# A change to a kernel

A Trainium2 kernel in raw Bass. Each change is traced through the code before it is run; then its result is given, and at the end why.

## The inputs

From the reference program:

~~~python
kernel_name = 'mk_flamingo_gated_d1_seqx_r4_20d72e'
~~~

The reference program's inputs, by name, type and shape:

~~~text
x: float32 [8, 512, 256]
ctx_1024: float32 [8, 64, 256]
mask_Bx1xSxS2_if1: int32 [8, 1, 512, 64]
g_xattn: float32 [1]
g_ffn: float32 [1]
L0_xattn_Wq: float32 [256, 256]
L0_xattn_bq: float32 [256]
L0_xattn_Wo: float32 [256, 256]
L0_xattn_bo: float32 [256]
L0_ffn_kernel: bfloat16 [256, 256]
L0_ffn_input_scale: float32 [1]
L0_ffn_kernel_scale: float32 [1]
L0_ffn_bias: bfloat16 [256]
~~~

## The kernel

This version passes the check below. Parts that the changes do not touch are left out, as marked.

~~~python
from contextlib import ExitStack
import numpy as np
import concourse.bass as bass
from concourse import mybir
ALU = mybir.AluOpType
ACT = mybir.ActivationFunctionType
AX_X = mybir.AxisListType.X
F32 = mybir.dt.float32
F32R = mybir.dt.float32r
BF16 = mybir.dt.bfloat16
FP8 = mybir.dt.float8e4
I32 = mybir.dt.int32
P = 128
MASKED = -(2.0 ** 100)
EPS = 1e-5
FP8_MAX = 240.0
def constants(D, H, KEYS):
# ... lines 18 to 20 left out
    ident = np.eye(P, dtype=np.float32)
    own_head = (row[:, None] // DK == np.arange(P // DK)[None, :]).astype(np.float32)
    own_half = ((np.arange(D)[None, :] // DK) % 2 == row[:, None] // KEYS).astype(np.float32)
    den = np.zeros((P, 2, 2, 2, 8), np.float32)
# ... lines 25 to 29 left out
    shift = np.zeros((P, pairs, 2, KEYS), np.float32)
# ... lines 31 to 37 left out
def build(nc, x, mask, mask_t, ctx_t, ctx_v, wq_t, bq_col, bq_row, wo_t, bo_row, gates, w_ffn, s_in, s_k, bias_row,
          const_f32, const_b16, out):
    B, S, D = x.shape
    KEYS = mask.shape[2]
    H = 16
    DK = D // H
    TILES = S // P
    HALVES = D // P
    HPH = P // DK
    GROUPS = 4
    SHIFT_ROWS = KEYS + 2 * H
# ... lines 49 to 53 left out
    assert (S, D, KEYS, DK, HALVES) == (512, 256, 64, 16, 2) and B % 2 == 0
    with ExitStack() as ctx:
        def sb(name, shape, dt=F32):
            return ctx.enter_context(nc.sbuf_tensor(name, shape, dt))
        def sem(name):
            return ctx.enter_context(nc.semaphore(name))
        cf = sb("cf", [P, P + HPH + D + 64 + 2])
        ident = cf[:, 0:P]
# ... lines 62 to 68 left out
        ones_b = cb[:, 9 * P:10 * P]
# ... lines 70 to 73 left out
        wo_hi = sb("wo_hi", [P, HALVES, D], F32R)
        wo_lo = sb("wo_lo", [P, HALVES, D], F32R)
# ... lines 76 to 90 left out
        ctxT = sb("ctxT", [P, HALVES, B * KEYS])
        kT = sb("kT", [P, HALVES, B * KEYS])
        kT_hi = sb("kT_hi", [P, HALVES, B * KEYS], F32R)
        kT_lo = sb("kT_lo", [P, HALVES, B * KEYS], F32R)
        k_stack = sb("k_stack", [STACK, HALVES, PAIRS_PER_HALF, B * KEYS], F32R)
        minus_half = sb("minus_half", [P, TILES])
        x_all = sb("x_all", [P, B, TILES, D])
        mask_i = [sb(f"mask_i{p}", [P, TILES, KEYS], I32) for p in range(2)]
        mask_ti = [sb(f"mask_ti{p}", [KEYS, S], I32) for p in range(2)]
        ctx2 = [sb(f"ctx2{p}", [P, HALVES, P]) for p in range(2)]
        stats = sb("stats", [P, TILES, 6])
        mv = sb("mv", [P, TILES, 2])
        vare = sb("vare", [P, TILES])
        rstd = sb("rstd", [P, TILES])
        z = sb("z", [P, TILES, D])
        z_hi = sb("z_hi", [P, HALVES, S], F32R)
        z_lo = sb("z_lo", [P, HALVES, S], F32R)
        flag = sb("flag", [P, S], BF16)
        qf = sb("qf", [P, HALVES, S])
# ... lines 110 to 112 left out
        k_hi = sb("k_hi", [P, HALVES, HPH, KEYS], F32R)
        k_pairs = [sb(f"k_pairs{p}", [STACK, HALVES * PAIRS_PER_HALF, 2, KEYS], F32R) for p in range(2)]
        v_blk = [sb(f"v_blk{p}", [P, D]) for p in range(2)]
        mbias = sb("mbias", [P, TILES, KEYS], BF16)
        shift = [sb(f"shift{p}", [SHIFT_ROWS, S], BF16) for p in range(2)]
        negmax = sb("negmax", [P, TILES, H])
        negmax_b = sb("negmax_b", [P, TILES, 2, H], BF16)
        probs = sb("probs", [P, 2 * GROUPS, S])
        pv = [sb(f"pv{p}", [P, HALVES, S]) for p in range(2)]
        den = sb("den", [P, S])
        rden = sb("rden", [P, TILES * H])
        rden_x = sb("rden_x", [P, TILES, HALVES, P])
        att = sb("att", [P, HALVES, S])
        att_hi = sb("att_hi", [P, HALVES, S], F32R)
        att_lo = sb("att_lo", [P, HALVES, S], F32R)
        wf_f, wf_c = (att[:, m].rearrange("p (k d) -> p k d", k=HALVES) for m in range(2))
        wf_e = pv[1][:, 0].rearrange("p (k d) -> p k d", k=HALVES)
        stats2 = sb("stats2", [P, TILES, 6])
        mv2 = sb("mv2", [P, TILES, 2])
        vare2 = sb("vare2", [P, TILES])
        rstd2 = sb("rstd2", [P, TILES])
        u = sb("u", [P, TILES, D], BF16)
        u8 = sb("u8", [P, HALVES, S], FP8)
        y = sb("y", [P, TILES, D], BF16)
        yb = sb("yb", [P, TILES, D], BF16)
        score = [ctx.enter_context(nc.psum_tensor(f"score{s}", [P, 2 * S], F32)) for s in range(2)]
        pv_ps = ctx.enter_context(nc.psum_tensor("pv_ps", [P, S], F32))
        den_ps = ctx.enter_context(nc.psum_tensor("den_ps", [P, S], F32))
        front_ps = ctx.enter_context(nc.psum_tensor("front_ps", [P, S], F32))
        rear_ps = ctx.enter_context(nc.psum_tensor("rear_ps", [P, S], F32))
# ... lines 143 to 148 stand in the diff
        c_loaded = sem("c_loaded")
        w_loaded = sem("w_loaded")
        x_loaded = [sem(f"x_loaded{b}") for b in range(2)]
        x_rest_loaded = sem("x_rest_loaded")
        m_loaded = [sem(f"m_loaded{p}") for p in range(2)]
# ... lines 154 to 170 left out
        stats_done = sem("stats_done")
        mv_done = sem("mv_done")
        vare_done = sem("vare_done")
        rstd_done = sem("rstd_done")
        z_ready = sem("z_ready")
# ... lines 176 to 179 left out
        mt_ready = sem("mt_ready")
        masked_counted = sem("masked_counted")
        flag_ready = sem("flag_ready")
# ... lines 183 to 195 left out
        shift_ready = sem("shift_ready")
# ... lines 197 to 200 left out
        den_copied = sem("den_copied")
        dent_done = sem("dent_done")
        rden_ready = sem("rden_ready")
        rdenx_ready = sem("rdenx_ready")
        rdent_done = sem("rdent_done")
        att_ready = sem("att_ready")
        atthi_ready = sem("atthi_ready")
        attlo_ready = sem("attlo_ready")
        wo_done = sem("wo_done")
        x1_ready = sem("x1_ready")
        stats2_done = sem("stats2_done")
        mv2_done = sem("mv2_done")
        vare2_done = sem("vare2_done")
        rstd2_done = sem("rstd2_done")
        u_ready = sem("u_ready")
        ut_done = sem("ut_done")
        u8_ready = sem("u8_ready")
        y_done = sem("y_done")
        y_ready = sem("y_ready")
        yb_ready = sem("yb_ready")
# ... lines 221 to 224 left out
        def wait(eng, s, n):
            if not (isinstance(n, int) and n <= 0):
                eng.wait_ge(s, n)
        def wait_all(eng, first, *rest):
            rest = [(s, n) for s, n in rest if not (isinstance(n, int) and n <= 0)]
            for _, n in rest:
                if not isinstance(n, int):
# ... lines 232 to 235 left out
        def all_iterations(eng, iteration):
            def plain(i):
                iteration(i, i % 2, ahead=i + 2 < B, front=0 <= i + 1 < B, current=0 <= i < B, rear=0 <= i - 1 < B,
# ... lines 239 to 241 left out
            with eng.Fori(0, (B - 4) // 2) as k:
                for h in range(2):
                    iteration(2 * k + (2 + h), h, ahead=True, front=True, current=True, rear=True, tail=True)
# ... lines 245 to 250 left out
        def _(sp):
# ... lines 252 to 267 left out
            def next_loads(b, k, p):
                wait_all(sp, (c_loaded, 16 * C_LOADS), (m_loaded[p], 48 * k), (mb_ready, b - 1), (mt_ready, b - 1),
                         (v_done, b - 1))
                batch_loads(bass.ds(b, 1), p)
            sp.dma_start(x_all[:, 0], x[0].rearrange("(t p) d -> p t d", p=P)).then_inc(x_loaded[0], 16)
# ... lines 273 to 282 left out
            sp.dma_start(x_all[:, 1], x[1].rearrange("(t p) d -> p t d", p=P)).then_inc(x_loaded[1], 16)
# ... lines 284 to 289 left out
            sp.dma_start(x_all[:, 2:B], x[2:B].rearrange("b (t p) d -> p b t d", p=P)).then_inc(x_rest_loaded, 16)
            def iteration(i, half, h, load):
                stack_q(i + 1)
                if load:
                    next_loads(i + 3, half + 1, h)
# ... lines 295 to 302 left out
            sp.dma_start(out[B - 2].rearrange("(t p) d -> p t d", p=P), x_all[:, B - 2]).then_inc(stored, 16)
            for h in range(2):
                sp.wait_ge(out_ready, 2 * B - 1 + h)
                sp.dma_start(out[B - 1, 2 * h * P:2 * (h + 1) * P].rearrange("(t p) d -> p t d", p=P),
                             x_all[:, B - 1, 2 * h:2 * h + 2]).then_inc(stored, 16)
            sp.wait_ge(stored, 16 * (B + 1))
        @block.gpsimd
        def _(pool):
            pool.memset(minus_half[:], -0.5)
# ... lines 312 to 314 left out
            def mask_bias(f, p):
                wait_all(pool, (half_ready, 1), (m_loaded[p], masks_of(f, p)),
                         (a_done, 4 * f))
                pool.tensor_scalar(mbias[:], mask_i[p][:], 0.0, MASKED, ALU.is_equal, ALU.mult).then_inc(mb_ready, 1)
            def mask_bias_by_key(e, p):
                wait_all(pool, (half_ready, 1), (m_loaded[p], masks_of(e, p)),
                         (b_done, 4 * e - 4))
                pool.tensor_scalar(shift[p][0:KEYS, :], mask_ti[p][:], 0.0, MASKED, ALU.is_equal,
                                   ALU.mult).then_inc(mt_ready, 1)
            def inverse_deviation(b, agg, first, result, first_done, result_done, agg_done, free):
                wait_all(pool, (half_ready, 1), (agg_done, b + 1),
                         (free, b))
                pool.tensor_scalar(first[:], agg[:, :, 1], EPS, None, ALU.add).then_inc(first_done, 1)
                wait(pool, first_done, b + 1)
                pool.tensor_tensor(result[:], first[:], minus_half[:], ALU.pow).then_inc(result_done, 1)
            def block_keys(f):
                if isinstance(f, int) and f == 0:
                    wait(pool, kt_ready, 2)
                wait(pool, a_done, 4 * f)
                shape = (P, HPH, KEYS)
                for m in range(HALVES):
                    ins = pool.tensor_tensor(k_hi[:, m],
                                             kT[:, m, bass.ds(f * KEYS, KEYS)].unsqueeze(1).broadcast_to(shape),
                                             own_head.unsqueeze(2).broadcast_to(shape), ALU.mult)
                ins.then_inc(khi_ready, 1)
            def q_low(f, m):
                wait(pool, qhi_ready, 2 * f + m + 1)
                wait(pool, q_staged, STAGED * f)
                pool.tensor_tensor(q_lo[:, m], qf[:, m], q_hi[:, m].bitcast(F32), ALU.subtract).then_inc(qlo_ready, 1)
            def att_low(r, m):
                wait(pool, atthi_ready, 2 * r + m + 1)
                pool.tensor_tensor(att_lo[:, m], att[:, m], att_hi[:, m].bitcast(F32), ALU.subtract).then_inc(attlo_ready, 1)
# ... lines 347 to 353 left out
                for n, part in enumerate((bo_part[0], bo_part[1], bo_rest)):
                    pool.tensor_copy(bo_rows[32 * n:32 * n + 1], part[32 * n:32 * n + 1]).then_inc(bo_ready, 1)
                    pool.wait_ge(bo_ready, n + 1)
            def iteration(i, pc, ahead, front, current, rear, tail):
                is_first = isinstance(i, int) and i == -2
# ... lines 359 to 364 stand in the diff
                    inverse_deviation(t, mv2, vare2, rstd2, vare2_done, rstd2_done, mv2_done, u_ready)
                if front:
                    block_keys(f)
# ... lines 368 to 377 stand in the diff
                if rear:
                    att_low(r, 0)
                    att_low(r, 1)
            all_iterations(pool, iteration)
# ... lines 382 to 392 stand in the diff
            nc.scalar.activation(wq_hi[:], wq[:], ACT.Copy).then_inc(wqhi_ready, 1)
            act.wait_ge(kt_ready, 2)
            nc.scalar.activation(kT_hi[:], kT[:], ACT.Copy).then_inc(kthi_ready, 1)
            def z_high(f, m):
                wait(act, zt_done, 2 * f + m + 1)
                wait(act, q_done, 2 * f)
                nc.scalar.activation(z_hi[:, m], front_ps[:, :], ACT.Copy).then_inc(zhi_ready, 1)
            def q_high(f, m):
# ... lines 401 to 403 left out
                nc.scalar.activation(q_hi[:, m], qf[:, m], ACT.Copy).then_inc(qhi_ready, 1)
# ... lines 405 to 409 left out
            def key_pairs(f, p):
                if isinstance(f, int) and f == 0:
                    act.wait_ge(k_staged, STAGED)
                wait(act, b_done, 4 * f - 4)
                for h in range(2):
                    ins = nc.scalar.activation(
                        k_pairs[p][:, :, h],
                        k_stack[:, :, :, bass.ds(f * KEYS, KEYS)].rearrange("p m j n -> p (m j) n").bitcast(F32),
                        ACT.Copy, scale=own_in_pair[:, h:h + 1])
                ins.then_inc(kpairs_ready, 1)
            def den_copy(c):
                wait(act, pv_done, 4 * c + 4)
                wait(act, dent_done, c)
                nc.scalar.activation(den[:], den_ps[:, :], ACT.Copy).then_inc(den_copied, 1)
            def spread_reciprocals(r):
                wait(act, rden_ready, r + 1)
                nc.scalar.activation(rden_x[:].rearrange("p t m (h e) -> p (t m h) e", e=DK),
                                     rden[:].unsqueeze(2).broadcast_to((P, TILES * H, DK)),
                                     ACT.Copy).then_inc(rdenx_ready, 1)
            def u_quantise(t):
                wait_all(act, (scales_ready, 1), (ut_done, t + 1))
                nc.scalar.activation(u8[:], rear_b.rearrange("p (m s) -> p m s", m=HALVES), ACT.Copy,
                                     scale=sc[:, 3:4], saturate=False).then_inc(u8_ready, 1)
            def shift_copy(f, p):
                wait(act, nmt_done, f + 1)
                wait(act, b_done, 4 * f - 4)
                nc.scalar.activation(shift[p][KEYS:SHIFT_ROWS, :], front_b[KEYS:SHIFT_ROWS, 0:S],
                                     ACT.Copy).then_inc(shift_ready, 1)
            def pv_copy(c, p, m):
                wait(act, pv_done, 4 * c + 2 * m + 2)
                wait(act, att_ready, 2 * c - 2)
                nc.scalar.activation(pv[p][:, m], pv_ps[:, :], ACT.Copy).then_inc(pv_copied, 1)
            def att_high(r, m):
                wait(act, att_ready, 2 * r + m + 1)
                nc.scalar.activation(att_hi[:, m], att[:, m], ACT.Copy).then_inc(atthi_ready, 1)
            def store(t):
                wait(act, out_ready, 2 * t + 2)
                act.dma_start(out[bass.ds(t, 1)].rearrange("a (n p) d -> p a n d", p=P),
                              x_all[:, bass.ds(t, 1)]).then_inc(stored, 16)
            def y_scale(t, h):
                wait(act, y_done, 2 * t + h + 1)
                nc.scalar.activation(y[:, 2 * h:2 * h + 2], rear_ps[:, :].rearrange("p (a d) -> p a d", a=2), ACT.Copy,
                                     scale=sc[:, 4:5]).then_inc(y_ready, 1)
            def iteration(i, pc, ahead, front, current, rear, tail):
                is_first = isinstance(i, int) and i == -2
# ... lines 455 to 460 stand in the diff
                    act.wait_ge(w_loaded, 16 * W_LOADS)
                    nc.scalar.activation(tgate[:], gate[:], ACT.Tanh).then_inc(tanh_ready, 1)
                    nc.scalar.activation(wo_hi[:], wo[:], ACT.Copy).then_inc(wohi_ready, 1)
                if front:
                    z_high(f, 0)
# ... lines 466 to 468 left out
                if front:
                    z_high(f, 1)
                if rear:
                    spread_reciprocals(r)
# ... lines 473 to 476 left out
                if front:
                    q_high(f, 0)
                if current:
                    pv_copy(c, pc, 0)
# ... lines 481 to 484 left out
                if front:
# ... lines 486 to 488 left out
                if front:
                    key_pairs(f, pf)
                if current:
                    pv_copy(c, pc, 1)
                    den_copy(c)
# ... lines 494 to 509 stand in the diff
                nc.scalar.activation(u8[:, :, 2 * h * P:2 * (h + 1) * P],
                                     last_u[h].rearrange("p (m s) -> p m s", m=HALVES)[:, :, 2 * h * P:2 * (h + 1) * P],
                                     ACT.Copy, scale=sc[:, 3:4], saturate=False).then_inc(u8_ready, 1)
                act.wait_ge(y_done, 2 * B - 1 + h)
                nc.scalar.activation(y[:, 2 * h:2 * h + 2], last_y[h].rearrange("p (a d) -> p a d", a=2), ACT.Copy,
                                     scale=sc[:, 4:5]).then_inc(y_ready, 1)
        @block.vector
        def _(dve):
            def split_projection():
                dve.wait_ge(wqhi_ready, 1)
                nc.vector.tensor_tensor(wq_lo[:], wq[:], wq_hi[:].bitcast(F32), ALU.subtract).then_inc(wqlo_ready, 1)
                for m in range(HALVES):
                    dve.wait_ge(kt_done, m + 1)
                    nc.vector.tensor_scalar(kT[:, m], score[0][:, m * S:(m + 1) * S], bq[:, m:m + 1], None,
                                            ALU.add).then_inc(kt_ready, 1)
# ... lines 525 to 527 left out
            def prepare_scales():
                dve.wait_ge(tanh_ready, 1)
                dve.wait_ge(wohi_ready, 1)
                nc.vector.tensor_tensor(wo_lo[:], wo[:], wo_hi[:].bitcast(F32), ALU.subtract).then_inc(wolo_ready, 1)
                nc.vector.reciprocal(sc[:, 0:2], scale_in[:]).then_inc(wf_step, 1)
                dve.wait_ge(wf_step, 1)
                nc.vector.tensor_scalar(sc[:, 5:6], sc[:, 0:1], sc[:, 0:1], None, ALU.mult).then_inc(wf_step, 1)
                nc.vector.tensor_scalar(sc[:, 8:9], scale_in[:, 0:1], scale_in[:, 1:2], None, ALU.mult)
# ... lines 536 to 538 left out
                nc.vector.tensor_scalar(sc[:, 6:7], sc[:, 2:3], -0.5, 1.0, ALU.mult, ALU.add)
                nc.vector.tensor_scalar(sc[:, 7:8], sc[:, 2:3], 1.0, None, ALU.add).then_inc(wf_step, 1)
                dve.wait_ge(wf_step, 4)
                nc.vector.tensor_scalar(sc[:, 3:4], sc[:, 0:1], sc[:, 6:7], None, ALU.mult)
                nc.vector.tensor_scalar(sc[:, 4:5], sc[:, 8:9], sc[:, 7:8], None, ALU.mult).then_inc(scales_ready, 1)
            def prepare_ffn():
                nc.vector.tensor_scalar(wf_f, wf[:], sc[:, 1:2], None, ALU.mult).then_inc(wf_step, 1)
                dve.wait_ge(wf_step, 5)
                nc.vector.tensor_scalar(wf_c, wf_f, FP8_MAX, -FP8_MAX, ALU.min, ALU.max)
                nc.vector.tensor_scalar(wf_8h[:], wf_f, 0.5, None, ALU.mult, saturate=False).then_inc(wf_step, 1)
                dve.wait_ge(wf_step, 6)
                nc.vector.tensor_copy(wf_8[:], wf_c, saturate=False)
                nc.vector.tensor_scalar(wf_f, wf_8h[:], 2.0, None, ALU.mult).then_inc(wf_step, 1)
# ... lines 552 to 554 left out
                nc.vector.scalar_tensor_tensor(wf_e.rearrange("p a b -> p (a b)"), wf_c.rearrange("p a b -> p (a b)"),
                                               -2.0, wf_f.rearrange("p a b -> p (a b)"), ALU.mult,
                                               ALU.add).then_inc(wf_step, 1)
                dve.wait_ge(wf_step, 9)
                nc.vector.tensor_tensor(wf_q[:], wf_8[:], wf_e, ALU.add).then_inc(wfq_ready, 1)
            def layer_norm_stats(b, st, agg, first_done, second_done):
                for n in range(TILES):
                    ins = nc.vector.bn_stats(st[:, n], x_all[:, bass.ds(b, 1), n].rearrange("p a d -> p (a d)"))
                ins.then_inc(first_done, 1)
                wait_all(dve, (x_loaded[0], 16), (first_done, b + 1))
                for n in range(TILES):
                    ins = nc.vector.bn_aggr(agg[:, n], st[:, n])
                ins.then_inc(second_done, 1)
            def first_stats(e):
                if isinstance(e, int) and e < 2:
# ... lines 570 to 572 left out
                layer_norm_stats(e, stats, mv, stats_done, mv_done)
            def first_norm(e):
                wait(dve, rstd_done, e + 1)
                wait(dve, zt_done, 2 * e)
                for n in range(TILES):
# ... lines 578 to 586 stand in the diff
                wait(dve, q_done, 2 * f)
                nc.vector.tensor_tensor(z_lo[:, m], front_ps[:, :], z_hi[:, m].bitcast(F32),
                                        ALU.subtract).then_inc(zlo_ready, 1)
            def q_float(f, m):
                wait(dve, q_done, 2 * f + m + 1)
                wait(dve, flag_ready, f + 1)
                wait(dve, qlo_ready, 2 * f)
                nc.vector.scalar_tensor_tensor(qf[:, m], front_ps[:, :], bq[:, m:m + 1], flag[:], ALU.add,
                                               ALU.mult).then_inc(qf_ready, 1)
            def block_values(f, p):
                wait(dve, v_done, f + 1)
                wait(dve, pv_done, 4 * f - 4)
                nc.vector.tensor_tensor(v_blk[p][:], front_ps[:, 0:D], own_half, ALU.mult).then_inc(vblk_ready, 1)
# ... lines 600 to 610 left out
            def reciprocals(r, ps):
                wait(dve, dent_done, r + 1)
                src = ps.rearrange("p (t a b m h e) -> p t a b m h e", t=TILES, a=2, b=2, m=2, h=2)
                dst = rden[:].rearrange("p (t m a b h) -> p t m a b h", t=TILES, m=2, a=2, b=2)
                for a in range(2):
                    for m in range(HALVES):
                        ins = nc.vector.reciprocal(dst[:, :, m, a], src[:, :, 1 - a, :, m, :, 0])
                ins.then_inc(rden_ready, 1)
            def attend(r, p, m, ps):
                wait(dve, rdent_done, 2 * r + m + 1)
                nc.vector.tensor_tensor(att[:, m], ps, pv[p][:, m], ALU.mult).then_inc(att_ready, 1)
            def residual(r, h, ps):
                wait(dve, wo_done, 2 * r + h + 1)
                xb = x_all[:, bass.ds(r, 1), 2 * h:2 * h + 2].rearrange("p a t d -> p (a t d)")
                nc.vector.scalar_tensor_tensor(xb, ps, tgate[:, 0:1], xb, ALU.mult,
                                               ALU.add).then_inc(x1_ready, 1)
            def second_norm(t):
                wait(dve, rstd2_done, t + 1)
                for n in range(TILES):
                    ins = nc.vector.tensor_scalar(u[:, n], x_all[:, bass.ds(t, 1), n].rearrange("p a d -> p (a d)"),
                                                  mv2[:, n, 0:1], rstd2[:, n:n + 1], ALU.subtract, ALU.mult)
                ins.then_inc(u_ready, 1)
            def add_bias(t, h):
                wait(dve, y_ready, 2 * t + h + 1)
                nc.vector.tensor_tensor(yb[:, 2 * h:2 * h + 2], y[:, 2 * h:2 * h + 2],
                                        bias_b[:].unsqueeze(1).broadcast_to((P, 2, D)), ALU.add).then_inc(yb_ready, 1)
            def output(t, h):
                wait(dve, yb_ready, 2 * t + h + 1)
                xb = x_all[:, bass.ds(t, 1), 2 * h:2 * h + 2].rearrange("p a t d -> p (a t d)")
                nc.vector.scalar_tensor_tensor(xb, yb[:, 2 * h:2 * h + 2].rearrange("p t d -> p (t d)"), tgate[:, 1:2],
                                               xb, ALU.mult, ALU.add).then_inc(out_ready, 1)
            def iteration(i, pc, ahead, front, current, rear, tail):
                is_first = isinstance(i, int) and i == -2
# ... lines 644 to 649 stand in the diff
                    first_stats(e)
                    dve.wait_ge(wq_loaded, 16)
# ... lines 652 to 660 stand in the diff
                    second_norm(t)
                if front:
                    z_low(f, 1)
                if is_second:
                    prepare_scales()
                if is_third:
                    prepare_ffn()
                if front:
                    q_float(f, 0)
                if later:
                    first_stats(e)
                if front:
                    q_float(f, 1)
                if later:
                    first_norm(e)
                if tail:
                    add_bias(t, 0)
                    output(t, 0)
                if front:
                    block_values(f, pf)
                if tail:
                    add_bias(t, 1)
                    output(t, 1)
                if rear:
                    attend(r, pf, 0, rear_ps[:, :])
                    attend(r, pf, 1, rear_ps[:, :])
# ... lines 687 to 738 stand in the diff
            pe.wait_ge(wq_loaded, 16)
            pe.wait_ge(ctx_loaded, 16)
            for m in range(HALVES):
                for k in range(HALVES):
# ... lines 743 to 761 stand in the diff
                for t in range(TILES):
                    ins = nc.tensor.transpose(front_ps[:, t * P:(t + 1) * P], z[:, t, m * P:(m + 1) * P], ident)
                ins.then_inc(zt_done, 1)
            def q_project(f, m):
                wait(pe, zlo_ready, 2 * f + 2)
                if m == 1:
                    wait(pe, qf_ready, 2 * f + 1)
                if isinstance(f, int) and f == 0 and m == 0:
                    pe.wait_ge(wqlo_ready, 1)
                steps = [(a, b, k) for k in range(HALVES) for a, b in ((wq_hi, z_hi), (wq_lo, z_hi), (wq_hi, z_lo))]
                for n, (a, b, k) in enumerate(steps):
                    ins = mm(front_ps[:, :], a[:, k, m * P:(m + 1) * P], b[:, k], start=(n == 0),
                             stop=(n == len(steps) - 1))
                ins.then_inc(q_done, 1)
            def v_project(f, p):
                wait(pe, qf_ready, 2 * f + 2)
                wait(pe, m_loaded[p], masks_of(f, p))
                if isinstance(f, int) and f == 0:
                    wait(pe, half_ready, 1)
                for k in range(HALVES):
                    mm(front_ps[:, 0:D], ctx2[p][:, k], wq[:, k], start=(k == 0), stop=False)
                ins = mm(front_ps[:, 0:D], ones_line[:], bq_line[:], start=False, stop=True)
                ins.then_inc(v_done, 1)
            def scores_by_query(f, p, t):
# ... lines 786 to 788 left out
                if t < 2:
                    wait(pe, exp_done, 4 * f - 1 + t)
                    if isinstance(f, int) and f == 0 and t == 0:
# ... lines 792 to 794 left out
                for m in range(HALVES):
                    dst = score[t % 2][:, m * S:(m + 1) * S]
                    mm(dst, q_hi[:, m, t * P:(t + 1) * P], k_hi[:, m].rearrange("p h j -> p (h j)"), start=True,
                       stop=False)
                    ins = mm(dst, ident_b, mbias[:, t].unsqueeze(1).broadcast_to((P, HPH, KEYS)), start=False, stop=True)
                ins.then_inc(a_done, 1)
            def negmax_transpose(f, ahead):
                wait(pe, nm_ready, f + 1)
                if ahead:
                    wait(pe, flag_ready, f + 2)
                else:
                    wait(pe, vblk_ready, f + 1)
                for t in range(TILES):
                    ins = nc.tensor.transpose(front_b[KEYS:SHIFT_ROWS, t * P:(t + 1) * P],
                                              negmax_b[:, t].rearrange("p a h -> p (a h)"), ident_b)
                ins.then_inc(nmt_done, 1)
            def scores_by_key(c, p, g):
                wait(pe, q_staged, STAGED * (c + 1))
                wait(pe, kpairs_ready, c + 1)
                wait(pe, shift_ready, c + 1)
# ... lines 815 to 818 left out
                for n in range(2):
# ... lines 820 to 822 left out
                    mm(dst, k_pairs[p][:, pair].rearrange("p h j -> p (h j)"), q_stack[:, m, j], start=True, stop=False)
                    ins = mm(dst, shift_w[0:SHIFT_ROWS, pair], shift[p][:], start=False, stop=True)
                ins.then_inc(b_done, 1)
            def weigh_values(c, p, g):
                wait(pe, exp_done, 4 * c + g + 1)
                wait(pe, vblk_ready, c + 1)
                if g == 0:
                    wait(pe, den_copied, c)
                if g % 2 == 0:
                    wait(pe, pv_copied, 2 * c + g // 2)
                for n in range(2):
                    pair = 2 * g + n
                    m, j = divmod(pair, 4)
                    mm(pv_ps[32 * j:32 * j + 32, :], v_blk[p][:, 32 * pair:32 * pair + 32], probs[:, pair], start=True,
                       stop=True)
                for n in range(2):
# ... lines 839 to 841 left out
                    ins = mm(den_ps[32 * jd:32 * jd + 32, :], den_w[:, m], probs[:, pair], start=(m == 0), stop=(m == 1))
                ins.then_inc(pv_done, 1)
            def den_transpose(r):
                wait(pe, den_copied, r + 1)
                wait(pe, x1_ready, 2 * r)
# ... lines 847 to 852 stand in the diff
                    wait(pe, y_ready, 2 * r)
                if m == 1:
                    wait(pe, att_ready, 2 * r + 1)
                for t in range(TILES):
                    ins = nc.tensor.transpose(rear_ps[:, t * P:(t + 1) * P], rden_x[:, t, m], ident)
                ins.then_inc(rdent_done, 1)
            def out_project(r, h, banks=None):
                wait(pe, attlo_ready, 2 * r + 2)
                if isinstance(r, int) and r == 0 and h == 0:
                    pe.wait_ge(wolo_ready, 1)
                    pe.wait_ge(bo_ready, 3)
                if h == 1 and not banks:
# ... lines 865 to 872 stand in the diff
                ins.then_inc(wo_done, 1)
            def u_transpose(r, rear):
                wait(pe, u_ready, r + 1)
                if rear:
                    wait(pe, rden_ready, r + 2)
                else:
                    wait(pe, x1_ready, 2 * r + 2)
                for m in range(HALVES):
                    for t in range(TILES):
                        ins = nc.tensor.transpose(rear_b[:, m * S + t * P:m * S + (t + 1) * P],
                                                  u[:, t, m * P:(m + 1) * P], ident_b)
                ins.then_inc(ut_done, 1)
            def ffn(r, h):
                if h == 0:
                    wait_all(pe, (wfq_ready, 1), (u8_ready, r + 1))
                else:
                    wait_all(pe, (wfq_ready, 1), (y_ready, 2 * r + 1))
                for t in (2 * h, 2 * h + 1):
                    for m in range(HALVES):
                        ins = mm(rear_ps[:, (t % 2) * D:(t % 2 + 1) * D], u8[:, m, t * P:(t + 1) * P], wf_q[:, m],
# ... lines 893 to 898 stand in the diff
                    z_transpose(f, 0)
                if current:
                    scores_by_key(c, pc, 0)
                if rear:
                    den_transpose(r)
                if current:
                    scores_by_key(c, pc, 1)
                if front:
                    z_transpose(f, 1)
                if current:
                    weigh_values(c, pc, 0)
                    scores_by_key(c, pc, 2)
                if tail:
                    u_transpose(t, rear)
                if front:
                    q_project(f, 0)
                if current:
                    weigh_values(c, pc, 1)
                if tail:
                    ffn(t, 0)
                if current:
                    scores_by_key(c, pc, 3)
                if front:
                    q_project(f, 1)
                if tail:
                    ffn(t, 1)
                if current:
                    weigh_values(c, pc, 2)
                if front:
                    v_project(f, pf)
                if rear:
                    rden_transpose(r, 0)
                if current:
                    weigh_values(c, pc, 3)
                if rear:
                    rden_transpose(r, 1)
# ... lines 935 to 971 stand in the diff
                pe.wait_ge(u_ready, B + h)
                for m in range(HALVES):
                    for t in (2 * h, 2 * h + 1):
                        ins = nc.tensor.transpose(last_u[h][:, m * S + t * P:m * S + (t + 1) * P],
                                                  u[:, t, m * P:(m + 1) * P], ident_b)
                ins.then_inc(ut_done, 1)
            for h in range(2):
                pe.wait_ge(u8_ready, B + h)
                pe.wait_ge(rden_ready, B)
                for t in (2 * h, 2 * h + 1):
                    for m in range(HALVES):
                        ins = mm(last_y[h][:, (t % 2) * D:(t % 2 + 1) * D], u8[:, m, t * P:(t + 1) * P], wf_q[:, m],
# ... lines 984 to 1027 left out
~~~

## The check

Each version is built for the chip and then run in the instruction-level simulator with its race detector on. The run must end, and the outputs must be finite and agree with the reference within bounds. A version can fail by a data race, a semaphore race, a deadlock, NaN or inf, wrong values, a read of memory that it has not written, or a refusal by the build. The simulator fills memory that was never written with NaN and refuses most reads of bytes that still belong to an earlier tile.

## Change 1, to the kernel above

~~~diff
--- before.py
+++ after.py
@@ -143,6 +143,7 @@
         front_b = front_ps[:, :].bitcast(BF16)
         rear_b = rear_ps[:, :].bitcast(BF16)
         last_den, last_rden, last_wo = front_ps[:, :], (score[0][:, 0:S], score[0][:, S:2 * S]), (score[1][:, 0:S], score[1][:, S:2 * S])
+        last_att, last_att_hi, last_att_lo = qf, z_hi, z_lo
         last_u, last_y = (pv_ps[:, :].bitcast(BF16), rear_b), (den_ps[:, :], front_ps[:, :])
         wq_loaded = sem("wq_loaded")
         ctx_loaded = sem("ctx_loaded")
@@ -359,6 +360,8 @@
                 is_second = isinstance(i, int) and i == -1
                 is_third = isinstance(i, int) and i == 0
                 later = ahead and not (isinstance(i, int) and i == -2)
+                is_last = isinstance(i, int) and i == B - 1
+                inner_rear = rear and not is_last
                 f, r, e, t = i + 1, i - 1, i + 2, i - 2
                 pf = 1 - pc
                 if tail:
@@ -368,10 +371,13 @@
                     mask_bias(f, pf)
                 if is_second:
                     split_bo()
-                if ahead:
+                if is_first:
                     inverse_deviation(e, mv, vare, rstd, vare_done, rstd_done, mv_done, z_ready)
                 if front:
                     q_low(f, 0)
+                if later:
+                    inverse_deviation(e, mv, vare, rstd, vare_done, rstd_done, mv_done, z_ready)
+                if front:
                     q_low(f, 1)
                 if ahead:
                     mask_bias_by_key(e, pc)
@@ -382,11 +388,10 @@
             inverse_deviation(B - 2, mv2, vare2, rstd2, vare2_done, rstd2_done, mv2_done, u_ready)
             for h in range(2):
                 half = slice(2 * h, 2 * h + 2)
-                pool.wait_ge(mv2_done, B + h)
-                pool.wait_ge(u_ready, B - 1)
-                pool.tensor_scalar(vare2[:, half], mv2[:, half, 1], EPS, None, ALU.add).then_inc(vare2_done, 1)
-                pool.wait_ge(vare2_done, B + h)
-                pool.tensor_tensor(rstd2[:, half], vare2[:, half], minus_half[:, half], ALU.pow).then_inc(rstd2_done, 1)
+                pool.wait_ge(mv_done, B + h + 1)
+                pool.tensor_scalar(vare[:, half], mv[:, half, 1], EPS, None, ALU.add).then_inc(vare_done, 1)
+                pool.wait_ge(vare_done, B + h + 1)
+                pool.tensor_tensor(rstd[:, half], vare[:, half], minus_half[:, half], ALU.pow).then_inc(rstd_done, 1)
         @block.scalar
         def _(act):
             act.wait_ge(wq_loaded, 16)
@@ -455,6 +460,8 @@
                 is_second = isinstance(i, int) and i == -1
                 is_third = isinstance(i, int) and i == 0
                 later = ahead and not (isinstance(i, int) and i == -2)
+                is_last = isinstance(i, int) and i == B - 1
+                inner_rear = rear and not is_last
                 c, f, r, t = i, i + 1, i - 1, i - 2
                 pf = 1 - pc
                 if is_second:
@@ -494,16 +501,18 @@
                 if rear:
                     att_high(r, 0)
                     att_high(r, 1)
+                if is_last:
+                    spread_reciprocals(B - 1)
                 if front:
                     shift_copy(f, pf)
                 if tail:
                     store(t)
             all_iterations(act, iteration)
-            spread_reciprocals(B - 1)
+            for m in range(HALVES):
+                act.wait_ge(att_ready, 2 * B - 1 + m)
+                nc.scalar.activation(last_att_hi[:, m], last_att[:, m], ACT.Copy).then_inc(atthi_ready, 1)
             u_quantise(B - 2)
-            att_high(B - 1, 0)
             y_scale(B - 2, 0)
-            att_high(B - 1, 1)
             y_scale(B - 2, 1)
             for h in range(2):
                 act.wait_ge(ut_done, B + h)
@@ -578,9 +587,9 @@
                     ins = nc.vector.tensor_scalar(z[:, n], x_all[:, bass.ds(e, 1), n].rearrange("p a d -> p (a d)"),
                                                   mv[:, n, 0:1], rstd[:, n:n + 1], ALU.subtract, ALU.mult)
                 ins.then_inc(z_ready, 1)
-            def unmasked_flag(e):
+            def unmasked_flag(e, bank):
                 wait(dve, masked_counted, e + 1)
-                nc.vector.tensor_scalar(flag[:], front_ps[:, :], KEYS * MASKED, None,
+                nc.vector.tensor_scalar(flag[:], bank, KEYS * MASKED, None,
                                         ALU.not_equal).then_inc(flag_ready, 1)
             def z_low(f, m):
                 wait(dve, zhi_ready, 2 * f + m + 1)
@@ -644,6 +653,8 @@
                 is_second = isinstance(i, int) and i == -1
                 is_third = isinstance(i, int) and i == 0
                 later = ahead and not (isinstance(i, int) and i == -2)
+                is_last = isinstance(i, int) and i == B - 1
+                inner_rear = rear and not is_last
                 f, r, e, t = i + 1, i - 1, i + 2, i - 2
                 pf = 1 - pc
                 if is_first:
@@ -652,9 +663,11 @@
                     first_norm(e)
                     dve.wait_ge(c_loaded, 16 * C_LOADS)
                     split_projection()
+                if front:
+                    z_low(f, 0)
+                if is_second:
                     split_keys()
-                if front:
-                    z_low(f, 0)
+                    unmasked_flag(f, den_ps[:, :])
                 if rear:
                     reciprocals(r, rear_ps[:, :])
                 if tail:
@@ -687,52 +700,55 @@
                 if front:
                     row_max(f, 0)
                     row_max(f, 1)
-                if ahead:
-                    unmasked_flag(e)
+                if later:
+                    unmasked_flag(e, front_ps[:, :])
                 if front:
                     row_max(f, 2)
+                if is_last:
+                    reciprocals(B - 1, last_den)
                 if rear:
                     residual(r, 0, rear_ps[:, :])
                 if front:
                     row_max(f, 3)
                     split_max(f)
-                if rear:
+                if inner_rear:
                     residual(r, 1, rear_ps[:, :])
                     wait_all(dve, (x_loaded[0], 16), (x1_ready, 2 * r + 2))
                     layer_norm_stats(r, stats2, mv2, stats2_done, mv2_done)
             all_iterations(dve, iteration)
             r = B - 1
-            reciprocals(r, last_den)
-            second_norm(B - 2)
             for m in range(HALVES):
-                attend(r, r % 2, m, last_rden[m])
+                dve.wait_ge(rdent_done, 2 * r + m + 1)
+                nc.vector.tensor_tensor(last_att[:, m], last_rden[m], pv[r % 2][:, m], ALU.mult).then_inc(att_ready, 1)
+            residual(r - 1, 1, rear_ps[:, :])
+            dve.wait_ge(x1_ready, 2 * r)
+            layer_norm_stats(r - 1, stats2, mv2, stats2_done, mv2_done)
             for m in range(HALVES):
                 dve.wait_ge(atthi_ready, 2 * r + m + 1)
-                nc.vector.tensor_tensor(att_lo[:, m], att[:, m], att_hi[:, m].bitcast(F32),
+                nc.vector.tensor_tensor(last_att_lo[:, m], last_att[:, m], last_att_hi[:, m].bitcast(F32),
                                         ALU.subtract).then_inc(attlo_ready, 1)
-            add_bias(B - 2, 0)
-            add_bias(B - 2, 1)
-            output(B - 2, 0)
-            output(B - 2, 1)
+            second_norm(r - 1)
             for h in range(2):
                 residual(r, h, last_wo[h])
                 dve.wait_ge(x1_ready, 2 * r + h + 1)
                 for n in (2 * h, 2 * h + 1):
-                    ins = nc.vector.bn_stats(stats2[:, n], x_all[:, r, n])
-                ins.then_inc(stats2_done, 1)
-                dve.wait_ge(stats2_done, B + h)
+                    ins = nc.vector.bn_stats(stats[:, n], x_all[:, r, n])
+                ins.then_inc(stats_done, 1)
+                dve.wait_ge(stats_done, B + h + 1)
                 for n in (2 * h, 2 * h + 1):
-                    ins = nc.vector.bn_aggr(mv2[:, n], stats2[:, n])
-                ins.then_inc(mv2_done, 1)
+                    ins = nc.vector.bn_aggr(mv[:, n], stats[:, n])
+                ins.then_inc(mv_done, 1)
             for h in range(2):
-                dve.wait_ge(rstd2_done, B + h)
+                dve.wait_ge(rstd_done, B + h + 1)
+                dve.wait_ge(ut_done, r)
                 for n in (2 * h, 2 * h + 1):
-                    ins = nc.vector.tensor_scalar(u[:, n], x_all[:, r, n], mv2[:, n, 0:1], rstd2[:, n:n + 1],
+                    ins = nc.vector.tensor_scalar(u[:, n], x_all[:, r, n], mv[:, n, 0:1], rstd[:, n:n + 1],
                                                   ALU.subtract, ALU.mult)
                 ins.then_inc(u_ready, 1)
-            for h in range(2):
-                add_bias(r, h)
-                output(r, h)
+            for b in (r - 1, r):
+                for h in range(2):
+                    add_bias(b, h)
+                    output(b, h)
         @block.tensor
         def _(pe):
             mm = nc.tensor.matmul
@@ -743,19 +759,17 @@
                     ins = mm(score[0][:, m * S:(m + 1) * S], wq[:, k, m * P:(m + 1) * P], ctxT[:, k], start=(k == 0),
                              stop=(k == HALVES - 1))
                 ins.then_inc(kt_done, 1)
-            def count_masked(e, p):
+            def count_masked(e, p, bank):
+                wait(pe, mt_ready, e + 1)
                 if isinstance(e, int) and e == 0:
                     pe.wait_ge(c_loaded, 16 * C_LOADS)
-                wait(pe, mt_ready, e + 1)
                 wait(pe, vblk_ready, e)
-                mm(front_ps[:, :], ones_b[0:KEYS], shift[p][0:KEYS], start=True, stop=True).then_inc(masked_counted, 1)
+                mm(bank, ones_b[0:KEYS], shift[p][0:KEYS], start=True, stop=True).then_inc(masked_counted, 1)
             def z_transpose(f, m):
                 wait(pe, z_ready, f + 1)
                 if isinstance(f, int) and f == 0 and m == 0:
                     pe.wait_ge(c_loaded, 16 * C_LOADS)
-                if m == 0 and isinstance(f, int) and f == 0:
-                    wait(pe, flag_ready, 1)
-                elif m == 0:
+                if m == 0:
                     wait(pe, shift_ready, f)
                 else:
                     wait(pe, zlo_ready, 2 * f + 1)
@@ -847,6 +861,12 @@
                 for t in range(TILES):
                     ins = nc.tensor.transpose(rear_ps[:, t * P:(t + 1) * P], den[:, t * P:(t + 1) * P], ident)
                 ins.then_inc(dent_done, 1)
+            def last_den_transpose():
+                pe.wait_ge(den_copied, B)
+                pe.wait_ge(shift_ready, B)
+                for t in range(TILES):
+                    ins = nc.tensor.transpose(last_den[:, t * P:(t + 1) * P], den[:, t * P:(t + 1) * P], ident)
+                ins.then_inc(dent_done, 1)
             def rden_transpose(r, m):
                 wait(pe, rdenx_ready, r + 1)
                 if m == 0:
@@ -865,8 +885,8 @@
                     wait(pe, x1_ready, 2 * r + 1)
                 for t in (2 * h, 2 * h + 1):
                     dst = (banks[h] if banks else rear_ps[:, :])[:, (t % 2) * D:(t % 2 + 1) * D]
-                    steps = [(a, w, m) for m in range(HALVES)
-                             for a, w in ((att_hi, wo_hi), (att_lo, wo_hi), (att_hi, wo_lo))]
+                    hi, lo = (last_att_hi, last_att_lo) if banks else (att_hi, att_lo)
+                    steps = [(a, w, m) for m in range(HALVES) for a, w in ((hi, wo_hi), (lo, wo_hi), (hi, wo_lo))]
                     for n, (a, w, m) in enumerate(steps):
                         mm(dst, a[:, m, t * P:(t + 1) * P], w[:, m], start=(n == 0), stop=False)
                     ins = mm(dst, ones_b[0:BO_ROWS], bo_rows[:], start=False, stop=True)
@@ -893,6 +913,12 @@
                                  start=(m == 0), stop=(m == HALVES - 1))
                 ins.then_inc(y_done, 1)
             def iteration(i, pc, ahead, front, current, rear, tail):
+                is_first = isinstance(i, int) and i == -2
+                is_second = isinstance(i, int) and i == -1
+                is_third = isinstance(i, int) and i == 0
+                later = ahead and not (isinstance(i, int) and i == -2)
+                is_last = isinstance(i, int) and i == B - 1
+                inner_rear = rear and not is_last
                 c, f, r, e, t = i, i + 1, i - 1, i + 2, i - 2
                 pf = 1 - pc
                 if front:
@@ -935,37 +961,37 @@
                 if front:
                     scores_by_query(f, pf, 0)
                     scores_by_query(f, pf, 1)
-                if ahead:
-                    count_masked(e, pc)
+                if is_first:
+                    count_masked(e, pc, den_ps[:, :])
+                if later:
+                    count_masked(e, pc, front_ps[:, :])
                 if front:
                     scores_by_query(f, pf, 2)
+                if is_last:
+                    last_den_transpose()
                 if rear:
                     out_project(r, 0)
                 if front:
                     scores_by_query(f, pf, 3)
-                if rear:
+                if inner_rear:
                     out_project(r, 1)
                 if front:
                     negmax_transpose(f, ahead)
             all_iterations(pe, iteration)
             r = B - 1
-            pe.wait_ge(den_copied, B)
-            pe.wait_ge(shift_ready, B)
-            for t in range(TILES):
-                ins = nc.tensor.transpose(last_den[:, t * P:(t + 1) * P], den[:, t * P:(t + 1) * P], ident)
-            ins.then_inc(dent_done, 1)
-            u_transpose(B - 2, False)
             pe.wait_ge(rdenx_ready, B)
             pe.wait_ge(exp_done, 4 * B - 1)
             for m in range(HALVES):
                 for t in range(TILES):
                     ins = nc.tensor.transpose(last_rden[m][:, t * P:(t + 1) * P], rden_x[:, t, m], ident)
                 ins.then_inc(rdent_done, 1)
-            ffn(B - 2, 0)
+            out_project(r - 1, 1)
             pe.wait_ge(exp_done, 4 * B)
             out_project(r, 0, last_wo)
-            ffn(B - 2, 1)
             out_project(r, 1, last_wo)
+            u_transpose(r - 1, False)
+            ffn(r - 1, 0)
+            ffn(r - 1, 1)
             pe.wait_ge(pv_copied, 2 * B)
             pe.wait_ge(y_ready, 2 * B - 2)
             for h in range(2):
~~~

### Trace

1. Hunks in order.
 - Aliases: `last_att, last_att_hi, last_att_lo = qf, z_hi, z_lo`.
 - Pool: the `later` `inverse_deviation(e)` moves between `q_low(f, 0)` and `q_low(f, 1)`. The epilogue uses `mv`, `vare`, `rstd` and their semaphores for the last batch.
 - ACT: `spread_reciprocals(B - 1)` moves into the last iteration. The last `att_high` becomes two activations into `z_hi`, placed before `u_quantise(B - 2)`.
 - DVE: the batch-0 flag is read from `den_ps` in iteration -1, and `split_keys` follows `z_low(f, 0)`. `reciprocals(B - 1)` moves into the last iteration and `residual(B - 2, 1)` into the epilogue. Attention output goes to `qf`. `add_bias`/`output` of B-2 move to the very end.
 - PE: `count_masked` takes a bank, `z_transpose(0, 0)` loses its `flag_ready` wait, `last_den_transpose` is added, and the epilogue is reordered.

2. Does the batch-0 mask count on `den_ps` lack a guard? PE writes it at i=-2 after `mt_ready` 1. DVE reads it after `masked_counted` 1, ahead of `block_values(0)`. The first `den_ps` write by `weigh_values(0)` waits `vblk_ready` 1, a later DVE increment than the flag. `q_float(0, 0)` waits `flag_ready` 1. With `front_ps` unused by that count, `z_transpose(0, 0)` has nothing to overwrite. For e=1, `count_masked` on `front_ps` waits `vblk_ready` 1 and `negmax_transpose(0)` waits `flag_ready` 2. Ordered.

3. Could the Pool move form a cycle? `first_norm(e)` on DVE now depends on `q_low(f, 0)`, which needs `qhi_ready` 2f+1 and `q_staged` STAGED*f. The first follows from `q_float(f, 0)`, earlier on DVE than `first_norm(e)`; the second belongs to batch f-1. Next, `inverse_deviation(e)` needs `mv_done` e+1 from `first_stats(e)`, which also precedes `first_norm(e)`. No printed line closes a loop; ACT lines 473 to 476 are left out.

4. Last iteration, i=B-1, r=B-2. `last_den_transpose` waits `den_copied` B and `shift_ready` B; ACT issues `den_copy(B-1)` before the two `att_high` calls, so it does not need `out_project(r, 0)`. `reciprocals(B - 1, last_den)` overwrites `rden` after both `attend(r)` calls, whose `rdent_done` waits imply that the previous spread has read `rden`. The spread overwrites `rden_x` after `rden_ready` B, which follows `dent_done` B, issued on PE behind both `rden_transpose` calls; matmuls complete in program order by the Trainium skill's TensorE page. No overlap.

5. Epilogue attention buffers. DVE writes `qf` after `rdent_done` 2B-1. That descends from `weigh_values`, `scores_by_key`, and so `q_staged` STAGED*B, after the last readers of `qf`. `z_hi` and `z_lo` were last read by `q_project(B-1)`, whose `q_done` precedes those same steps. `pv[1]` is filled by ACT before the spread that raises `rdenx_ready` to B. `atthi_ready` goes 2B-2, 2B-1, 2B, as awaited. The aliases hold F32, F32R and F32R, like the buffers they replace.

6. Does `attlo_ready`, raised by Pool and then DVE, allow a mistaken wait? PE waits 2B-2 for `out_project(B-2, 1)`. DVE increments only after `residual(B-2, 1)`, which needs `wo_done` 2B-2 from that very projection. Pool's increments are therefore in first.

7. Epilogue progress. PE: `rden` transposes, `out_project(B-2, 1)` with `x1_ready` 2B-3, both last projections with `attlo_ready` 2B, `u_transpose(B-2)` with `u_ready` B-1 and `x1_ready` 2B-2, then both `ffn`. DVE supplies these in the same order: `last_att`, `residual(B-2, 1)`, stats, `last_att_lo`, `second_norm(B-2)`. Pool's `inverse_deviation(B-2)` sees `mv2_done` B-1. For the last batch, `stats_done`, `mv_done`, `vare_done` and `rstd_done` start at B, so B+1 and B+2 match. The added `dve.wait_ge(ut_done, r)` guards the overwrite of `u`. It reaches the end.

8. The delayed `add_bias(B - 2, h)` reads `y[:, 2 * h:2 * h + 2]`. What now holds back the ACT write of the last batch into those bytes? In the previous order, `add_bias(B-2)` came on DVE before the last `residual` and `u_ready` B, and ACT's last `y` write descends from `u_ready`. Now DVE issues, in order: last `u` for h=0 (`u_ready` B), last `u` for h=1 (`u_ready` B+1), then `add_bias(B-2, 0)`, `output(B-2, 0)`, `add_bias(B-2, 1)`.

9. The waits above the overwrite, traced backwards. ACT runs `act.wait_ge(y_done, 2 * B - 1 + h)` then writes `y[:, 2 * h:2 * h + 2]`.
 - PE's matmuls into `last_y[h]` wait `u8_ready` B+h and `rden_ready` B.
 - `u8` waits `ut_done` B+h.
 - The transposes wait `u_ready` B+h; before them stand `pv_copied` 2B and `y_ready` 2B-2.
 - `y_ready` is ACT's own increment and says that `y` was written, not read.
 
 Because both transposes precede the matmuls, the chain reaches back to `u_ready` B+1, the DVE instruction immediately before `add_bias(B-2, 0)`, and no further.

10. Is there another edge? `yb_ready`, raised by the reads of `y`, is awaited in `output`, on DVE itself. `out_ready` is awaited by SP and by `store(t)`, whose last ACT call is t=B-3. The ACT epilogue between `y_scale(B - 2, 1)` and the last write is printed in full and waits on neither. So `y[:, 0:2]` and `y[:, 2:4]` are each read by DVE and overwritten by ACT with no order. The engines are independent processors that synchronise only through semaphores, as the Trainium skill's big-picture page states. Probable timing has the reads finish first, leaving values right, but DVE still runs `output(B-2, 0)` before the second read, and nothing enforces it.

11. Remaining places: `u8` for the last batch is written after `ut_done` B, issued behind `ffn(B-2, 1)` on PE. `last_u[1]` on `rear_ps` has `y_ready` 2B-2, and `last_y[1]` on `front_ps` has `rden_ready` B. These are closed.

12. Weighing: every other moved access has a closing wait, and no cycle appears. The one open pair is DVE reading `y` of B-2 against ACT writing `y` of B-1, and it is unordered on every schedule. The forecast is that the race detector reports a data race on `y` in the epilogue.

Verdict before the run: it fails with a data race (chance of passing: 8 in 100).

### Result

The version failed with a data race.

~~~text
RaceCondition: Single-core race (core 0)
WRITE(y) without proper synchronization with prior op READ(y) which is DVE instruction #400, but this WRITE is only synchronized with DVE instructions through #399.
Prior Instruction I-1752 : DVE TensorTensor wait:S[y_ready]>=13 out=[dt.bfloat16@yb_set:[[1024, 128], [1, 512]]] in=[dt.bfloat16@y_set:[[1024, 128], [1, 512]], dt.bfloat16@bias_b_set:[[256, 128], [0, 2], [1, 256]]] op=AluOpType.add  update:S[yb_ready]++1
Current Instruction I-1005 : ACT Activation wait:S[y_done]>=15 out=[dt.bfloat16@y_set:[[1024, 128], [1, 512]]] in=[dt.float32@den_ps_set:[[512, 128], [1, 512]], 0, dt.float32@sc_set+4:[[9, 128], [1, 1]], 0] func=ActivationFunctionType.Copy  update:S[y_ready]++1
~~~

## Trying a fix

Step 10 found this fault. With B = 8, DVE's `y_ready` 13 is `add_bias(6, 0)`, the read numbered #400; ACT's `y_done` 15 is the last-batch write for h=0. Synchronisation through #399 ends at step 9's `u_ready` B+1. The h=1 pair needs the same guard.

~~~diff
--- before.py
+++ after.py
@@ -520,4 +520,5 @@
                                      last_u[h].rearrange("p (m s) -> p m s", m=HALVES)[:, :, 2 * h * P:2 * (h + 1) * P],
                                      ACT.Copy, scale=sc[:, 3:4], saturate=False).then_inc(u8_ready, 1)
+                act.wait_ge(yb_ready, 2 * B - 3 + h)
                 act.wait_ge(y_done, 2 * B - 1 + h)
                 nc.scalar.activation(y[:, 2 * h:2 * h + 2], last_y[h].rearrange("p (a d) -> p a d", a=2), ACT.Copy,
~~~

`yb_ready` reaches 2B-3+h when `add_bias(B - 2, h)` has finished reading its half of `y`, so both halves are closed. DVE reaches those reads needing only the earlier `y_scale` results and the last `u` writes, none of which depends on the guarded ACT writes, so no cycle arises. All `yb_ready` increments come from DVE in order. The remaining risk is a reordered epilogue access or a left-out line that the first race hid. Chance of passing: 93 in 100.

The patched version passed the check.

The run confirms that the one added wait is enough for the check; it was not run on a chip. The patch cures the fault: each half of `y` is overwritten only after the matching batch B-2 read. It gives up the overlap of ACT's last `y` writes with those reads, which a single buffer forbids; the wait for h = 0 also holds the ACT instructions queued behind it, such as the last `u8` write for h = 1. The whole change stays. The run did not test the h = 1 guard alone.

## Why change 1 failed

The deciding rule, that engines are ordered only by semaphores and that unsynchronised access is a real hazard, comes from the Trainium skill's big-picture page. Before the change, both `add_bias` calls of batch B-2 stood ahead of the last `u` writes in DVE's queue, so `u_ready` covered them. A chip is exposed too. Whether timing would corrupt values there is not run.

The trace in hindsight. The forecast was right, and by the true cause. Steps 8 to 10 decided it. Step 3 could not see ACT lines 473 to 476; the patched version keeps the Pool move and ends, which settles that doubt for the simulator. The remark in step 10 that probable timing has the reads finish first is a guess, not run. The message names only the h = 0 half; by the code the h = 1 half is open in the same way, and the added wait covers it as well.

To carry over. When a consumer of a single buffer is moved later in one engine's queue, trace the next overwrite's wait chain back to that engine and check that it reaches the moved read. A semaphore that the overwriting engine raises on its own writes does not show that the data was read.
